# DLRM tower: embedding lookup, pairwise feature products and a three-layer MLP

A Trainium2 kernel in raw Bass, and a series of changes to it. Each change is traced through the code, then its result is given.

Each iteration handles 256 samples as two tiles of 128: GpSimd gathers 18 embedding features per tile, and eight further features are picked by TensorE matmuls of resident tables with one-hot matrices that the Vector engine builds from ids converted on the Scalar engine. Picked and transposed features pass through two alternating `group_ps` banks into `embT` as a high and a low part, and `gram_step` multiplies them into two alternating `gram_ps` buffers. The products are copied to `gram`, transposed to `gramT`, summed into `z`, transposed again into `zT` and fed to three layers whose accumulators share `mlp_ps`; `h2T` and `y_row` lie inside `zT` and `h1T`. TensorE, the Scalar engine and the Vector engine each walk the list `ORDER`, with the second tile's pairs and all layers running one iteration late. Counting semaphores, awaited at values scaled by the iteration number, order all engines and DMAs.

## The inputs

The reference program's inputs, by name, type and shape:

~~~text
r_dense_x: float32 [2048, 128]
ids: int32 [2048, 26]
tbl_0: float32 [125000, 128]
tbl_1: float32 [1000, 128]
tbl_2: float32 [12500, 128]
tbl_3: float32 [12500, 128]
tbl_4: float32 [12500, 128]
tbl_5: float32 [12500, 128]
tbl_6: float32 [12500, 128]
tbl_7: float32 [12500, 128]
tbl_8: float32 [12500, 128]
tbl_9: float32 [1250, 128]
tbl_10: float32 [12500, 128]
tbl_11: float32 [12500, 128]
tbl_12: float32 [1000, 128]
tbl_13: float32 [1000, 128]
tbl_14: float32 [1000, 128]
tbl_15: float32 [1250, 128]
tbl_16: float32 [1000, 128]
tbl_17: float32 [1000, 128]
tbl_18: float32 [1000, 128]
tbl_19: float32 [1250, 128]
tbl_20: float32 [1000, 128]
tbl_21: float32 [1250, 128]
tbl_22: float32 [1000, 128]
tbl_23: float32 [1000, 128]
tbl_24: float32 [1000, 128]
tbl_25: float32 [1000, 128]
W_top1: float32 [479, 512]
b_top1: float32 [512]
W_top2: float32 [512, 256]
b_top2: float32 [256]
W_top3: float32 [256, 1]
~~~

## The kernel

This version passes the check below.

~~~python
from contextlib import ExitStack
import concourse.bass as bass
from concourse import mybir
ALU = mybir.AluOpType
ACT = mybir.ActivationFunctionType
F32 = mybir.dt.float32
F32R = mybir.dt.float32r
I32 = mybir.dt.int32
P = 128
SPARSE = 26
FEATS = SPARSE + 1
FPAD = 32
GSLOTS = FEATS + 1
GCOLS = 2 * GSLOTS - 2
LOW0 = GSLOTS - 1
D = 128
TILE = 128
TPI = 2
NB = TILE * TPI
QUADS = TILE // 4
STEPS = 8
QPS = QUADS // STEPS
GSN = TPI * STEPS
PICKED = [1, 12, 13, 14, 16, 17, 18, 20]
GATHERED = [f for f in range(SPARSE) if f not in PICKED]
NP_, NGA = len(PICKED), len(GATHERED)
SLOTS = GATHERED + [SPARSE] + PICKED
ROWS, CHUNKS = 125, 8
OH_BUFS = 2
HALF = len(PICKED) // 2
T_GROUPS = [range(g, min(g + 4, NGA + 1)) for g in range(0, NGA + 1, 4)]
NT = len(T_GROUPS)
NTURNS = TPI * NT
NGROUPS = NP_ + NTURNS
ORDER = [
    ("pick", 0), ("turn", 0, 0), ("pick", 1), ("turn", 0, 1), ("pick", 2), ("turn", 0, 2), ("pairs", 1),
    ("pick", 3), ("turn", 0, 3), ("pick", 4), ("turn", 0, 4), ("pick", 5), ("turn", 1, 0),
    ("pick", 6), ("turn", 1, 1), ("pick", 7), ("turn", 1, 2), ("layer", 0),
    ("gram", 0, 0), ("gram", 0, 1), ("turn", 1, 3), ("layer", 1), ("gram", 0, 2), ("gram", 0, 3), ("turn", 1, 4), ("layer", 2),
    ("gram", 0, 4), ("gram", 0, 5), ("layer", 3), ("gram", 0, 6), ("gram", 0, 7), ("layer", 4),
    ("gram", 1, 0), ("gram", 1, 1), ("layer", 5), ("gram", 1, 2), ("gram", 1, 3), ("layer", 6),
    ("gram", 1, 4), ("gram", 1, 5), ("pairs", 0), ("gram", 1, 6), ("gram", 1, 7),
]
CONVERT_AT = ("pick", 4)
BANKED = [e for e in ORDER if e[0] in ("pick", "turn")]
TURNS = [e for e in ORDER if e[0] == "turn"]
assert NP_ % 2 == 0 and NGROUPS % 2 == 0 and len(BANKED) == NGROUPS
def steps(first):
    return [e for e in ORDER if not (first and (e[0] == "layer" or e == ("pairs", 1)))]
def group(*what):
    return BANKED.index(what)
def turned(t):
    return group("turn", t, NT - 1) + 1
def pair_blocks():
    return [
        (1, 0, 0, 16, 16, 11),
        (1, 0, 0, 8, 8, 8),
        (1, 0, 16, 8, 24, 3),
        (3, 8, 0, 4, 4, 4),
        (6, 4, 0, 2, 2, 2),
        (1, 0, 24, 2, 26, 1),
        (13, 2, 0, 1, 1, 1),
    ]
def pair_order():
    def row(f, g):
        f, g = sorted((SLOTS[f], SLOTS[g]))
        return f * (FEATS - 1) - f * (f - 1) // 2 + g - f - 1
    return [row(f0 + n * step + r, g0 + n * step + c)
            for blocks, step, f0, rows, g0, cols in pair_blocks()
            for n in range(blocks) for r in range(rows) for c in range(cols)]
NPAIRS = FEATS * (FEATS - 1) // 2
KC = 4
ZPAD = (KC - 1) * P
def dlrm_tower(nc, dense_x, ids, picked_ids, tables, w1_pairs, w1_dense, b1, w2, b2, w3, out):
    B = dense_x.shape[0]
    ITERS = B // NB
    H1 = w1_pairs.shape[1]
    H2 = w2.shape[1]
    O1, O2 = H1 // P, H2 // P
    with ExitStack() as ctx:
        def sb(name, shape, dt=F32):
            return ctx.enter_context(nc.sbuf_tensor(name, shape, dt))
        def sem(name):
            return ctx.enter_context(nc.semaphore(name))
        idx = [sb(f"idx{t}", [P, SPARSE], I32) for t in range(TPI)]
        emb = [sb(f"emb{t}", [P, NGA + 1, D]) for t in range(TPI)]
        HIGH, LOW = 0, 1
        embT = sb("embT", [P, TPI, QUADS, 2, 4, FPAD], F32R)
        table_hi = sb("table_hi", [P, NP_, CHUNKS, D], F32R)
        table_lo = sb("table_lo", [P, NP_, CHUNKS, D], F32R)
        pids = sb("pids", [P, NP_, NB], I32)
        pidf = pids.bitcast(F32)
        onehot = [sb(f"onehot{k}", [P, CHUNKS, NB], F32R) for k in range(OH_BUFS)]
        row_int = sb("row_int", [P, 1], I32)
        row0 = sb("row0", [P, 1])
        dense = [sb(f"dense{t}", [P, D]) for t in range(TPI)]
        grams = sb("grams", [P, 2, GCOLS, FPAD])
        gram = grams[:, 0]
        gramT = grams[:, 1]
        z = sb("z", [P, ZPAD])
        zT = sb("zT", [P, KC, NB])
        h1T = sb("h1T", [P, O1, NB])
        h2T = zT[:, 0:O2, :]
        y_row = h1T[0:1, 0, :]
        w1_sb = sb("w1_sb", [P, KC, H1])
        w2_sb = sb("w2_sb", [P, O1, H2])
        small = sb("small", [P, O2 + O1 + O2])
        w3_sb, b1_sb, b2_sb = small[:, 0:O2], small[:, O2:O2 + O1], small[:, O2 + O1:O2 + O1 + O2]
        ident = sb("ident", [P, P])
        staged = [buf[0:ROWS, at:at + CHUNKS * D] for buf, size in (
            (grams.rearrange("p r x f -> p (r x f)"), 2 * GCOLS * FPAD), (zT.rearrange("p c b -> p (c b)"), KC * NB),
            (h1T.rearrange("p c b -> p (c b)"), O1 * NB), (w1_sb.rearrange("p c n -> p (c n)"), KC * H1),
            (w2_sb.rearrange("p c n -> p (c n)"), O1 * H2))
            for at in range(0, size - CHUNKS * D + 1, CHUNKS * D)][:NP_]
        assert len(staged) == NP_
        group_ps = [ctx.enter_context(nc.psum_tensor(f"group_ps{k}", [P, 512], F32)) for k in range(2)]
        gram_ps = [ctx.enter_context(nc.psum_tensor(f"gram_ps{k}", [P, 2, 512], F32)) for k in range(2)]
        mlp_ps = ctx.enter_context(nc.psum_tensor("mlp_ps", [P, 1024], F32))
        s_weights = sem("s_weights")
        s_zero = sem("s_zero")
        s_zpad = sem("s_zpad")
        s_ident0 = sem("s_ident0")
        s_ident = sem("s_ident")
        s_rows = sem("s_rows")
        s_row0 = sem("s_row0")
        s_staged = [sem(f"s_staged{k}") for k in range(NP_)]
        s_hi = sem("s_hi")
        s_lo = sem("s_lo")
        s_pids = [sem(f"s_pids{h}") for h in range(2)]
        s_pidf = [sem(f"s_pidf{h}") for h in range(2)]
        s_onehot = sem("s_onehot")
        s_ids = [sem(f"s_ids{t}") for t in range(TPI)]
        s_dense = [sem(f"s_dense{t}") for t in range(TPI)]
        s_dense1 = [sem(f"s_dense1{t}") for t in range(TPI)]
        s_gathered = [sem(f"s_gathered{t}") for t in range(TPI)]
        s_gathering = sem("s_gathering")
        s_group = sem("s_group")
        s_out = sem("s_out")
        s_low = sem("s_low")
        s_gram = sem("s_gram")
        s_gout = sem("s_gout")
        s_gramT = sem("s_gramT")
        s_sum = sem("s_sum")
        s_z = sem("s_z")
        s_zt = sem("s_zt")
        s_zT = sem("s_zT")
        s_h1 = sem("s_h1")
        s_h1T = sem("s_h1T")
        s_h2 = sem("s_h2")
        s_h2T = sem("s_h2T")
        s_y = sem("s_y")
        s_yrow = sem("s_yrow")
        s_stored = sem("s_stored")
        ids_t = ids.rearrange("(n p) f -> n p f", p=TILE)
        dense_t = dense_x.rearrange("(n p) d -> n p d", p=TILE)
        out_t = out.rearrange("(n a b) o -> n a (b o)", a=1, b=NB)
        WEIGHT_LOADS = 7
        block = ctx.enter_context(nc.Block())
        @block.sync
        def _(sp):
            def load_ids(i, t):
                sp.dma_start(idx[t][:], ids_t[i * TPI + t]).then_inc(s_ids[t], 16)
            def load_dense(i, t):
                sp.dma_start(emb[t][:, NGA, :], dense_t[i * TPI + t]).then_inc(s_dense[t], 16)
            def load_dense1(i, t):
                sp.dma_start(dense[t][:], dense_t[i * TPI + t]).then_inc(s_dense1[t], 16)
            def load_pids(i, h):
                part = slice(h * HALF, (h + 1) * HALF)
                sp.dma_start(pids[:, part, :], picked_ids[i][part].partition_broadcast(P)).then_inc(s_pids[h], 16)
            def store(i):
                sp.wait_ge(s_yrow, i + 1)
                sp.dma_start(out_t[i], y_row[:]).then_inc(s_stored, 16)
            load_ids(0, 0)
            load_ids(0, 1)
            load_pids(0, 0)
            load_pids(0, 1)
            for k, f in enumerate(PICKED):
                rows = tables[f].rearrange("(p c) d -> p (c d)", c=CHUNKS)
                for p0, p1 in ((0, ROWS // 16 * 16), (ROWS // 16 * 16, ROWS)):
                    sp.dma_start(staged[k][p0:p1, :], rows[p0:p1]).then_inc(s_staged[k], 16)
            load_dense(0, 0)
            load_dense(0, 1)
            sp.wait_ge(s_zero, 2)
            sp.dma_start(w1_sb[:, 0:KC - 2, :],
                         w1_pairs[0:(KC - 2) * P].rearrange("(c p) n -> p c n", p=P)).then_inc(s_weights, 16)
            sp.dma_start(w1_sb[0:NPAIRS - (KC - 2) * P, KC - 2, :], w1_pairs[(KC - 2) * P:NPAIRS]).then_inc(s_weights, 16)
            sp.dma_start(w1_sb[:, KC - 1, :], w1_dense).then_inc(s_weights, 16)
            sp.dma_start(w2_sb[:], w2.rearrange("(c p) n -> p c n", p=P)).then_inc(s_weights, 16)
            with nc.allow_non_contiguous_dma(reason="small vectors"):
                sp.dma_start(w3_sb, w3.rearrange("(c p) n -> p (c n)", p=P)).then_inc(s_weights, 16)
                sp.dma_start(b1_sb, b1.rearrange("(c p) -> p c", p=P)).then_inc(s_weights, 16)
                sp.dma_start(b2_sb, b2.rearrange("(c p) -> p c", p=P)).then_inc(s_weights, 16)
            def alongside(i, first):
                sp.wait_ge(s_gathered[0], i * (16 * NGA) + 16 * NGA)
                load_ids(i + 1, 0)
                if not first:
                    sp.wait_ge(s_zt, i * TPI - 1)
                    load_dense1(i, 0)
                sp.wait_ge(s_onehot, i * NP_ + HALF)
                load_pids(i + 1, 0)
                if not first:
                    sp.wait_ge(s_zt, i * TPI)
                    load_dense1(i, 1)
                sp.wait_ge(s_group, i * NGROUPS + turned(0))
                load_dense(i + 1, 0)
                sp.wait_ge(s_gathered[1], i * (16 * NGA) + 16 * NGA)
                load_ids(i + 1, 1)
                sp.wait_ge(s_onehot, i * NP_ + NP_)
                load_pids(i + 1, 1)
                sp.wait_ge(s_group, i * NGROUPS + turned(1))
                load_dense(i + 1, 1)
                if not first:
                    store(i - 1)
            for t in range(TPI):
                load_dense1(0, t)
            alongside(0, True)
            with sp.Fori(1, ITERS - 1) as i:
                alongside(i, False)
            for t in range(TPI):
                sp.wait_ge(s_zt, (ITERS - 2) * TPI + t + 1)
                load_dense1(ITERS - 1, t)
            store(ITERS - 2)
            store(ITERS - 1)
            sp.wait_ge(s_stored, 16 * ITERS)
        @block.gpsimd
        def _(pool):
            nc.gpsimd.iota(row_int[:], pattern=[[0, 1]], base=0, channel_multiplier=-CHUNKS).then_inc(s_rows, 1)
            nc.gpsimd.memset(ident[:], 0.0).then_inc(s_ident0, 1)
            pool.wait_ge(s_ident0, 1)
            nc.gpsimd.affine_select(out=ident[:], in_=ident[:], compare_op=ALU.not_equal, fill=1.0, base=0,
                                    pattern=[[-1, P]], channel_multiplier=1).then_inc(s_ident, 1)
            def gathers(i, first):
                for t in range(TPI):
                    pool.wait_ge(s_ids[t], i * 16 + 16)
                    if not first:
                        pool.wait_ge(s_group, i * NGROUPS + (turned(t) - NGROUPS))
                    pool.sem_inc(s_gathering, 1)
                    for n, f in enumerate(GATHERED):
                        nc.gpsimd.indirect_dma_start(
                            out=emb[t][:, n, :], out_offset=None, in_=tables[f],
                            in_offset=bass.IndirectOffsetOnAxis(ap=idx[t][:, f:f + 1], axis=0),
                        ).then_inc(s_gathered[t], 16)
            gathers(0, True)
            with pool.Fori(1, ITERS) as i:
                gathers(i, False)
        @block.tensor
        def _(pe):
            pe.wait_ge(s_ident, 1)
            def wait_bank(i, n, first):
                before = BANKED[n - 2]
                if first and n < 2:
                    return
                if before[0] == "turn":
                    pe.wait_ge(s_low, i * NTURNS + (TURNS.index(before) + 1 - (NTURNS if n < 2 else 0)))
                else:
                    pe.wait_ge(s_out, i * NGROUPS + (n - 1))
            def pick(i, k, first):
                n = group("pick", k)
                wait_bank(i, n, first)
                if first:
                    pe.wait_ge(s_lo, k + 1)
                pe.wait_ge(s_onehot, i * NP_ + k + 1)
                for r, part in enumerate((table_hi, table_lo)):
                    for c in range(CHUNKS):
                        mm = pe.matmul(group_ps[n % 2][:, r * NB:(r + 1) * NB], part[0:ROWS, k, c, :],
                                       onehot[k % OH_BUFS][0:ROWS, c, :], start=(c == 0), stop=(c == CHUNKS - 1))
                mm.then_inc(s_group, 1)
            def turn(i, t, g, first):
                n = group("turn", t, g)
                if g == 0:
                    pe.wait_ge(s_gathered[t], i * (16 * NGA) + 16 * NGA)
                    pe.wait_ge(s_dense[t], i * 16 + 16)
                wait_bank(i, n, first)
                for k, f in enumerate(T_GROUPS[g]):
                    mm = pe.transpose(group_ps[n % 2][:, k * P:(k + 1) * P], emb[t][:, f, :], ident[:])
                mm.then_inc(s_group, 1)
            def gram_step(i, t, m, first):
                if m == 0:
                    pe.wait_ge(s_out, i * NGROUPS + max(turned(t), group("pick", NP_ - 1) + 1))
                    pe.wait_ge(s_low, i * NTURNS + TURNS.index(("turn", t, NT - 1)) + 1)
                n = t * STEPS + m
                if not (first and n < 2):
                    pe.wait_ge(s_gout, i * GSN + (n - 1))
                for k in range(QPS):
                    q = m * QPS + k
                    products = gram_ps[n % 2][:, k // 2, (k % 2) * 8 * GSLOTS:(k % 2 + 1) * 8 * GSLOTS]
                    mm = pe.matmul(products.rearrange("p (s r g) -> p r s g", s=4, r=2),
                                   embT[:, t, q, HIGH].rearrange("d s f -> d (s f)"),
                                   embT[:, t, q, :, :, 0:GSLOTS], start=True, stop=True)
                mm.then_inc(s_gram, 1)
            def pairs(i, t):
                pe.wait_ge(s_z, i * TPI + t + 1)
                if t > 0:
                    pe.wait_ge(s_zT, i * TPI + t)
                pe.wait_ge(s_dense1[t], i * 16 + 16)
                for c in range(KC):
                    rows = z[:, c * P:(c + 1) * P] if c < KC - 1 else dense[t][:]
                    mm = pe.transpose(mlp_ps[:, c * P:(c + 1) * P], rows, ident[:])
                mm.then_inc(s_zt, 1)
            def layer1(i, o, first):
                if o == 0:
                    pe.wait_ge(s_zT, i * TPI + TPI)
                elif o == O1 // 2 and not first:
                    pe.wait_ge(s_yrow, i)
                for c in range(KC):
                    mm = pe.matmul(mlp_ps[:, o * NB:(o + 1) * NB], w1_sb[:, c, o * P:(o + 1) * P], zT[:, c, :],
                                   start=(c == 0), stop=(c == KC - 1))
                if o % (O1 // 2) == O1 // 2 - 1:
                    mm.then_inc(s_h1, 1)
            def layer2(i, o):
                if o == 0:
                    pe.wait_ge(s_h1T, i * 2 + 2)
                for c in range(O1):
                    mm = pe.matmul(mlp_ps[:, o * NB:(o + 1) * NB], w2_sb[:, c, o * P:(o + 1) * P], h1T[:, c, :],
                                   start=(c == 0), stop=(c == O1 - 1))
                if o == O2 - 1:
                    mm.then_inc(s_h2, 1)
            def layer3(i):
                pe.wait_ge(s_h2T, i + 1)
                for c in range(O2):
                    mm = pe.matmul(mlp_ps[0:1, 512:512 + NB], w3_sb[:, c:c + 1], h2T[:, c, :],
                                   start=(c == 0), stop=(c == O2 - 1))
                mm.then_inc(s_y, 1)
            def layer(i, part, first):
                if part < O1:
                    layer1(i, part, first)
                elif part < O1 + O2:
                    layer2(i, part - O1)
                else:
                    layer3(i)
            def iteration(i, before, first_mlp=False):
                first = before is None
                for kind, *what in steps(first):
                    if kind == "pick":
                        pick(i, *what, first)
                    elif kind == "turn":
                        turn(i, *what, first)
                    elif kind == "gram":
                        gram_step(i, *what, first)
                    elif kind == "pairs":
                        pairs(i if what == [0] else before, *what)
                    else:
                        layer(before, *what, first_mlp)
            pe.wait_ge(s_zpad, 1)
            iteration(0, None)
            pe.wait_ge(s_weights, 16 * WEIGHT_LOADS)
            iteration(1, 0, True)
            with pe.Fori(2, ITERS) as i:
                iteration(i, i - 1)
            pairs(ITERS - 1, 1)
            for part in range(O1 + O2 + 1):
                layer(ITERS - 1, part, False)
        def gram_view(s, m):
            return gram[32 * s:32 * s + FPAD, :, m * QPS:(m + 1) * QPS].rearrange("f x (h q) -> f h q x", h=2)
        def gram_block(n, s):
            return gram_ps[n % 2][32 * s:32 * s + FPAD, :, 0:16 * GSLOTS].rearrange(
                "f h (q s x) -> f s h q x", s=4, x=2 * GSLOTS)[:, s, :, :, 1:1 + GCOLS]
        def turned_slots(t, g, part):
            slots = T_GROUPS[g]
            return embT[:, t, :, part, :, slots[0]:slots[-1] + 1].rearrange("d q s f -> d f s q")
        def turned_group(t, g):
            k = len(T_GROUPS[g])
            return group_ps[group("turn", t, g) % 2][:, 0:k * P].rearrange("d (f s q) -> d f s q", f=k, s=4)
        @block.scalar
        def _(act):
            def copy(o, x):
                return nc.scalar.activation(o, x, ACT.Copy)
            def convert_ids(i, h):
                act.wait_ge(s_pids[h], i * 16 + 16)
                part = slice(h * HALF, (h + 1) * HALF)
                nc.scalar.activation(pidf[:, part, :], pids[:, part, :], ACT.Identity,
                                     bias=row0[:, 0:1]).then_inc(s_pidf[h], 1)
            act.wait_ge(s_row0, 1)
            convert_ids(0, 0)
            convert_ids(0, 1)
            for k in range(NP_):
                act.wait_ge(s_staged[k], 32)
                copy(table_hi[0:ROWS, k].rearrange("p c d -> p (c d)"), staged[k]).then_inc(s_hi, 1)
            act.wait_ge(s_zero, 2)
            def take_picked(i, k, first):
                n = group("pick", k)
                act.wait_ge(s_group, i * NGROUPS + n + 1)
                if k == 0 and not first:
                    act.wait_ge(s_gram, i * GSN)
                copy(embT.rearrange("d t q r s f -> d r s (t q) f")[:, :, :, :, NGA + 1 + k],
                     group_ps[n % 2].rearrange("d (r s x) -> d r s x", r=2, s=4)).then_inc(s_out, 1)
            def take_turned(i, t, g, first):
                act.wait_ge(s_group, i * NGROUPS + group("turn", t, g) + 1)
                if g == 0 and not first:
                    act.wait_ge(s_gram, i * GSN + (STEPS * (t + 1) - GSN))
                copy(turned_slots(t, g, HIGH), turned_group(t, g)).then_inc(s_out, 1)
            def take_gram(i, t, m, first):
                n = t * STEPS + m
                act.wait_ge(s_gram, i * GSN + n + 1)
                if m == 0 and not (first and t == 0):
                    act.wait_ge(s_gramT, i * TPI + t)
                for s in range(4):
                    last = copy(gram_view(s, m), gram_block(n, s))
                last.then_inc(s_gout, 1)
            def hidden1(i, half, first):
                act.wait_ge(s_h1, i * 2 + half + 1)
                if half == 0 and not first:
                    act.wait_ge(s_stored, i * 16)
                for o in range(half * O1 // 2, (half + 1) * O1 // 2):
                    last = nc.scalar.activation(h1T[:, o, :], mlp_ps[:, o * NB:(o + 1) * NB], ACT.Relu,
                                                bias=b1_sb[:, o:o + 1])
                last.then_inc(s_h1T, 1)
            def hidden2(i):
                act.wait_ge(s_h2, i + 1)
                for o in range(O2):
                    last = nc.scalar.activation(h2T[:, o, :], mlp_ps[:, o * NB:(o + 1) * NB], ACT.Relu,
                                                bias=b2_sb[:, o:o + 1])
                last.then_inc(s_h2T, 1)
            def y_out(i):
                act.wait_ge(s_y, i + 1)
                copy(y_row, mlp_ps[0:1, 512:512 + NB]).then_inc(s_yrow, 1)
            def layer(i, part, first):
                if part in (O1 // 2 - 1, O1 - 1):
                    hidden1(i, part // (O1 // 2), first)
                elif part == O1 + O2 - 1:
                    hidden2(i)
                elif part == O1 + O2:
                    y_out(i)
            def iteration(i, before, first_mlp=False, last=False):
                first = before is None
                if not first:
                    convert_ids(i, 1)
                for kind, *what in steps(first):
                    if kind == "pick":
                        take_picked(i, *what, first)
                    elif kind == "turn":
                        take_turned(i, *what, first)
                    elif kind == "gram":
                        take_gram(i, *what, first)
                    elif kind == "layer":
                        layer(before, *what, first_mlp)
                    if (kind, *what) == CONVERT_AT and not last:
                        convert_ids(i + 1, 0)
            iteration(0, None)
            act.wait_ge(s_weights, 16 * WEIGHT_LOADS)
            iteration(1, 0, True)
            with act.Fori(2, ITERS - 1) as i:
                iteration(i, i - 1)
            iteration(ITERS - 1, ITERS - 2, last=True)
            for part in range(O1 + O2 + 1):
                layer(ITERS - 1, part, False)
        def pair_view(column0, f_in_rows, blocks, step, f0, rows, g0, cols):
            c0, r0 = (g0, f0) if f_in_rows else (f0, g0)
            nc_, nr = (cols, rows) if f_in_rows else (rows, cols)
            at = (column0 + c0) * FPAD + r0
            flat = gramT.rearrange("p x f -> p (x f)")
            if blocks == 1:
                v = gramT[:, column0 + c0:column0 + c0 + nc_, r0:r0 + nr].rearrange("p (n x) f -> p n x f", n=1)
            else:
                size = step * (FPAD + 1)
                whole = flat[:, at:at + (blocks - 1) * size]
                v = bass.AP(tensor=whole.tensor, offset=whole.offset,
                            ap=[list(whole.ap[0]), [size, blocks], [FPAD, nc_], [1, nr]])
            return v.rearrange("p n x f -> p n f x") if f_in_rows else v
        @block.vector
        def _(dve):
            copy = nc.vector.tensor_copy
            dve.wait_ge(s_rows, 1)
            copy(row0[:], row_int[:]).then_inc(s_row0, 1)
            nc.vector.memset(z[:, NPAIRS:ZPAD], 0.0).then_inc(s_zpad, 1)
            def one_hot(i, k, first):
                if k % HALF == 0:
                    dve.wait_ge(s_pidf[k // HALF], i + 1)
                if not (first and k < OH_BUFS):
                    n = group("pick", k - OH_BUFS) if k >= OH_BUFS else group("pick", k - OH_BUFS + NP_) - NGROUPS
                    dve.wait_ge(s_group, i * NGROUPS + (n + 1))
                for c in range(CHUNKS):
                    last = nc.vector.tensor_scalar(onehot[k % OH_BUFS][0:ROWS, c, :], pidf[0:ROWS, k, :],
                                                   float(c), None, ALU.is_equal)
                last.then_inc(s_onehot, 1)
            for k in range(OH_BUFS):
                one_hot(0, k, True)
            for k in range(NP_):
                dve.wait_ge(s_hi, k + 1)
                nc.vector.tensor_tensor(table_lo[0:ROWS, k].rearrange("p c d -> p (c d)"), staged[k],
                                        table_hi[0:ROWS, k].rearrange("p c d -> p (c d)"),
                                        ALU.subtract).then_inc(s_lo, 1)
            dve.wait_ge(s_zpad, 1)
            zeros = z[:, NPAIRS:NPAIRS + FPAD - FEATS]
            zeros = bass.AP(tensor=zeros.tensor, offset=zeros.offset, ap=[
                list(zeros.ap[0]), [0, TPI * QUADS * 2 * 4], [1, FPAD - FEATS]])
            copy(embT.rearrange("d t q r s f -> d (t q r s) f")[:, :, FEATS:FPAD], zeros).then_inc(s_zero, 1)
            dve.wait_ge(s_lo, NP_)
            nc.vector.memset(w1_sb[64:P, KC - 2, :], 0.0).then_inc(s_zero, 1)
            def low_part(i, t, g):
                n = group("turn", t, g)
                dve.wait_ge(s_out, i * NGROUPS + n + 1)
                nc.vector.tensor_tensor(turned_slots(t, g, LOW), turned_group(t, g), turned_slots(t, g, HIGH),
                                        ALU.subtract).then_inc(s_low, 1)
            def compress(i, t, first):
                dve.wait_ge(s_gout, i * GSN + STEPS * (t + 1))
                if not (first and t == 0):
                    dve.wait_ge(s_z, i * TPI + t)
                nc.vector.transpose(gramT.rearrange("p x f -> p (x f)"),
                                    gram.rearrange("p x q -> p (x q)")).then_inc(s_gramT, 1)
                dve.wait_ge(s_gramT, i * TPI + t + 1)
                if not (first and t == 0):
                    dve.wait_ge(s_zt, i * TPI + t)
                for term in range(2):
                    at = 0
                    for blocks, step, f0, rows, g0, cols in pair_blocks():
                        n = blocks * rows * cols
                        pair = z[:, at:at + n].rearrange("p (n r c) -> p n r c", n=blocks, r=rows)
                        rectangle = (blocks, step, f0, rows, g0, cols)
                        if term == 0:
                            last = nc.vector.tensor_tensor(pair, pair_view(-1, True, *rectangle),
                                                           pair_view(LOW0, True, *rectangle), ALU.add)
                        else:
                            last = nc.vector.tensor_tensor(pair, pair, pair_view(LOW0, False, *rectangle), ALU.add)
                        at += n
                    if term == 0:
                        last.then_inc(s_sum, 1)
                        dve.wait_ge(s_sum, i * TPI + t + 1)
                last.then_inc(s_z, 1)
            def pairs_out(i, t, first):
                dve.wait_ge(s_zt, i * TPI + t + 1)
                if t == 0 and not first:
                    dve.wait_ge(s_y, i)
                copy(zT[:, :, t * TILE:(t + 1) * TILE],
                     mlp_ps[:, 0:KC * P].rearrange("p (c b) -> p c b", c=KC)).then_inc(s_zT, 1)
            def iteration(i, before, last=False):
                first = before is None
                for kind, *what in steps(first):
                    if kind == "pick":
                        k = what[0] + OH_BUFS
                        if k < NP_:
                            one_hot(i, k, first)
                        elif not last:
                            one_hot(i + 1, k - NP_, False)
                    elif kind == "turn":
                        low_part(i, *what)
                    elif kind == "pairs":
                        pairs_out(i if what == [0] else before, *what, first)
                    elif kind == "gram" and what[1] == STEPS - 1:
                        compress(i, what[0], first)
            iteration(0, None)
            with dve.Fori(1, ITERS - 1) as i:
                iteration(i, i - 1)
            iteration(ITERS - 1, ITERS - 2, last=True)
            pairs_out(ITERS - 1, 1, False)
def kernel(**inputs):
    import numpy as np
    import concourse.bacc as bacc
    from concourse.bass_utils import run_bass_kernel_spmd
    nc = bacc.Bacc("TRN2", target_bir_lowering=False, num_devices=1)
    w1 = np.asarray(inputs["W_top1"])
    arrays = {
        "dense_x": inputs["r_dense_x"], "ids": inputs["ids"],
        "picked_ids": np.asarray(inputs["ids"]).reshape(-1, TPI, 4, QUADS, SPARSE)[..., PICKED].transpose(
            0, 4, 2, 1, 3).reshape(-1, NP_, NB),
        **{f"tbl_{f}": inputs[f"tbl_{f}"] for f in range(SPARSE)},
        "w1_pairs": w1[np.array(pair_order())], "w1_dense": w1[NPAIRS:],
        "b1": inputs["b_top1"], "w2": inputs["W_top2"], "b2": inputs["b_top2"], "w3": inputs["W_top3"],
    }
    arrays = {k: np.ascontiguousarray(v) for k, v in arrays.items()}
    ap = {k: nc.dram_tensor(k, v.shape, mybir.dt.from_np(v.dtype), kind="ExternalInput").ap()
          for k, v in arrays.items()}
    out = nc.dram_tensor("y", (arrays["ids"].shape[0], 1), F32, kind="ExternalOutput").ap()
    dlrm_tower(nc, ap["dense_x"], ap["ids"], ap["picked_ids"], [ap[f"tbl_{f}"] for f in range(SPARSE)],
               ap["w1_pairs"], ap["w1_dense"], ap["b1"], ap["w2"], ap["b2"], ap["w3"], out)
    r = run_bass_kernel_spmd(nc, [arrays], core_ids=[0])
    return r.results[0]["y"]
~~~

## The check

Each version is built for the chip and then run in the instruction-level simulator with its race detector on. The run must end, and the outputs must be finite and agree with the reference within bounds. A version can fail by a data race (a PSUM bank conflict among them), a semaphore race, a deadlock, NaN or inf, wrong values, a read of memory that it has not written, or a refusal by the build. The simulator fills memory that was never written with NaN and refuses most reads of bytes that still belong to an earlier tile.

## Change 1, to the kernel above

This one passes the check and is taken as given; a later change starts from it.

~~~diff
--- before.py
+++ after.py
@@ -46,7 +46,7 @@
 TURNS = [e for e in ORDER if e[0] == "turn"]
 assert NP_ % 2 == 0 and NGROUPS % 2 == 0 and len(BANKED) == NGROUPS
 def steps(first):
-    return [e for e in ORDER if not (first and (e[0] == "layer" or e == ("pairs", 1)))]
+    return [e for e in ORDER if not (first and (e[0] == "layer" or e in (("pairs", 1), ("add", 1), ("ids", 1))))]
 def group(*what):
     return BANKED.index(what)
 def turned(t):
@@ -139,6 +139,7 @@
         s_low = sem("s_low")
         s_gram = sem("s_gram")
         s_gout = sem("s_gout")
+        s_gout_dve = sem("s_gout_dve")
         s_gramT = sem("s_gramT")
         s_sum = sem("s_sum")
         s_z = sem("s_z")
~~~

## Change 2, on top of change 1

~~~diff
--- before.py
+++ after.py
@@ -33,15 +33,17 @@
 NTURNS = TPI * NT
 NGROUPS = NP_ + NTURNS
 ORDER = [
-    ("pick", 0), ("turn", 0, 0), ("pick", 1), ("turn", 0, 1), ("pick", 2), ("turn", 0, 2), ("pairs", 1),
-    ("pick", 3), ("turn", 0, 3), ("pick", 4), ("turn", 0, 4), ("pick", 5), ("turn", 1, 0),
-    ("pick", 6), ("turn", 1, 1), ("pick", 7), ("turn", 1, 2), ("layer", 0),
-    ("gram", 0, 0), ("gram", 0, 1), ("turn", 1, 3), ("layer", 1), ("gram", 0, 2), ("gram", 0, 3), ("turn", 1, 4), ("layer", 2),
-    ("gram", 0, 4), ("gram", 0, 5), ("layer", 3), ("gram", 0, 6), ("gram", 0, 7), ("layer", 4),
-    ("gram", 1, 0), ("gram", 1, 1), ("layer", 5), ("gram", 1, 2), ("gram", 1, 3), ("layer", 6),
-    ("gram", 1, 4), ("gram", 1, 5), ("pairs", 0), ("gram", 1, 6), ("gram", 1, 7),
+    ("pick", 0), ("ids", 1), ("onehot", 2), ("turn", 0, 0), ("pick", 1), ("add", 1), ("onehot", 3), ("turn", 0, 1),
+    ("pick", 2), ("onehot", 4), ("turn", 0, 2), ("pick", 3), ("onehot", 5), ("turn", 0, 3), ("pairs", 1),
+    ("pick", 4), ("onehot", 6), ("turn", 0, 4), ("layer", 0), ("pick", 5), ("onehot", 7), ("turn", 1, 0),
+    ("pick", 6), ("onehot", 0), ("turn", 1, 1), ("ids", 0), ("pick", 7), ("onehot", 1), ("turn", 1, 2),
+    ("gram", 0, 0), ("gram", 0, 1), ("turn", 1, 3), ("layer", 1), ("gram", 0, 2), ("gram", 0, 3), ("turn", 1, 4),
+    ("gram", 0, 4), ("gram", 0, 5), ("layer", 2), ("gram", 0, 6), ("gram", 0, 7), ("layer", 3),
+    ("gram", 1, 0), ("gram", 1, 1), ("layer", 4), ("add", 0), ("gram", 1, 2), ("gram", 1, 3), ("layer", 5),
+    ("gram", 1, 4), ("gram", 1, 5), ("layer", 6), ("gram", 1, 6), ("gram", 1, 7), ("pairs", 0),
 ]
-CONVERT_AT = ("pick", 4)
+GRAM_SHARES = [2] * STEPS + [1] * STEPS
+NSHARES = sum(map(bool, GRAM_SHARES))
 BANKED = [e for e in ORDER if e[0] in ("pick", "turn")]
 TURNS = [e for e in ORDER if e[0] == "turn"]
 assert NP_ % 2 == 0 and NGROUPS % 2 == 0 and len(BANKED) == NGROUPS
@@ -282,6 +284,8 @@
                 n = t * STEPS + m
                 if not (first and n < 2):
                     pe.wait_ge(s_gout, i * GSN + (n - 1))
+                    if GRAM_SHARES[(n - 2) % GSN]:
+                        pe.wait_ge(s_gout_dve, i * NSHARES + (sum(map(bool, GRAM_SHARES[:(n - 2) % GSN + 1])) - (NSHARES if n < 2 else 0)))
                 for k in range(QPS):
                     q = m * QPS + k
                     products = gram_ps[n % 2][:, k // 2, (k % 2) * 8 * GSLOTS:(k % 2 + 1) * 8 * GSLOTS]
@@ -340,7 +344,7 @@
                         gram_step(i, *what, first)
                     elif kind == "pairs":
                         pairs(i if what == [0] else before, *what)
-                    else:
+                    elif kind == "layer":
                         layer(before, *what, first_mlp)
             pe.wait_ge(s_zpad, 1)
             iteration(0, None)
@@ -395,7 +399,7 @@
                 act.wait_ge(s_gram, i * GSN + n + 1)
                 if m == 0 and not (first and t == 0):
                     act.wait_ge(s_gramT, i * TPI + t)
-                for s in range(4):
+                for s in range(4 - GRAM_SHARES[n]):
                     last = copy(gram_view(s, m), gram_block(n, s))
                 last.then_inc(s_gout, 1)
             def hidden1(i, half, first):
@@ -424,8 +428,6 @@
                     y_out(i)
             def iteration(i, before, first_mlp=False, last=False):
                 first = before is None
-                if not first:
-                    convert_ids(i, 1)
                 for kind, *what in steps(first):
                     if kind == "pick":
                         take_picked(i, *what, first)
@@ -435,7 +437,9 @@
                         take_gram(i, *what, first)
                     elif kind == "layer":
                         layer(before, *what, first_mlp)
-                    if (kind, *what) == CONVERT_AT and not last:
+                    elif kind == "ids" and what == [1]:
+                        convert_ids(i, 1)
+                    elif kind == "ids" and not last:
                         convert_ids(i + 1, 0)
             iteration(0, None)
             act.wait_ge(s_weights, 16 * WEIGHT_LOADS)
@@ -493,12 +497,22 @@
                 dve.wait_ge(s_out, i * NGROUPS + n + 1)
                 nc.vector.tensor_tensor(turned_slots(t, g, LOW), turned_group(t, g), turned_slots(t, g, HIGH),
                                         ALU.subtract).then_inc(s_low, 1)
-            def compress(i, t, first):
+            def take_gram_share(i, t, m, first):
+                n = t * STEPS + m
+                dve.wait_ge(s_gram, i * GSN + n + 1)
+                if m == 0 and not (first and t == 0):
+                    dve.wait_ge(s_gramT, i * TPI + t)
+                for s in range(4 - GRAM_SHARES[n], 4):
+                    last = copy(gram_view(s, m), gram_block(n, s))
+                last.then_inc(s_gout_dve, 1)
+            def turn_gram(i, t, first):
                 dve.wait_ge(s_gout, i * GSN + STEPS * (t + 1))
+                dve.wait_ge(s_gout_dve, i * NSHARES + sum(map(bool, GRAM_SHARES[:STEPS * (t + 1)])))
                 if not (first and t == 0):
                     dve.wait_ge(s_z, i * TPI + t)
                 nc.vector.transpose(gramT.rearrange("p x f -> p (x f)"),
                                     gram.rearrange("p x q -> p (x q)")).then_inc(s_gramT, 1)
+            def add_terms(i, t, first):
                 dve.wait_ge(s_gramT, i * TPI + t + 1)
                 if not (first and t == 0):
                     dve.wait_ge(s_zt, i * TPI + t)
@@ -537,12 +551,19 @@
                         low_part(i, *what)
                     elif kind == "pairs":
                         pairs_out(i if what == [0] else before, *what, first)
-                    elif kind == "gram" and what[1] == STEPS - 1:
-                        compress(i, what[0], first)
+                    elif kind == "gram":
+                        t, m = what
+                        if GRAM_SHARES[t * STEPS + m]:
+                            take_gram_share(i, t, m, first)
+                        if m == STEPS - 1:
+                            turn_gram(i, t, first)
+                    elif kind == "add":
+                        add_terms(i if what == [0] else before, *what, first)
             iteration(0, None)
             with dve.Fori(1, ITERS - 1) as i:
                 iteration(i, i - 1)
             iteration(ITERS - 1, ITERS - 2, last=True)
+            add_terms(ITERS - 1, 1, False)
             pairs_out(ITERS - 1, 1, False)
 def kernel(**inputs):
     import numpy as np
~~~

The change gives the Vector engine a share of the `gram` copies, splits `compress` into `turn_gram` and a later `add_terms`, and reorders `ORDER` with explicit `ids` entries. Two things are to be checked: whether `s_gout` and `s_gout_dve` together cover every reuse of `gram_ps` and the transpose of `gram`, and whether `one_hot`, still driven by `pick`, and `convert_ids` wait on each other without a cycle.

`GRAM_SHARES` has 16 nonzero entries, so `NSHARES` is 16. The Scalar engine copies blocks 0-1 in tile 0 and 0-2 in tile 1; the Vector engine copies the rest. Block `s` is partitions 32s to 32s+31 of both `gram_ps` and `gram`, so the engines may share a bank but never a quadrant, which the Trainium skill's page "PSUM — Partial Sum Buffer" reports as clean. Past steps 0 and 1 of iteration 0, `gram_step` n waits for 16i + n - 1 on both counts, which covers step n - 2, the last user of `gram_ps[n % 2]`. `turn_gram` waits for 16i + 8(t + 1) on both, so all four blocks are in `gram`; it also waits for `s_z` before overwriting `gramT`.

At `pick` 6, `one_hot(i + 1, 0)` needs `s_pidf[0]` at i + 2, from `("ids", 0)` behind `("turn", 1, 1)`. That turn needs `s_low` at 10i + 6, reached at `("turn", 1, 0)`, and the load needs `s_onehot` at 8i + 4. At `pick` 2, `one_hot(i, 4)` needs `("ids", 1)`, whose load needs `s_onehot` at 8i. Both counts precede the waiting call, so no cycle forms.

Verdict: it passes the check.

Result: the version passed the check.

## Change 3, on top of change 2

~~~diff
--- before.py
+++ after.py
@@ -33,16 +33,17 @@
 NTURNS = TPI * NT
 NGROUPS = NP_ + NTURNS
 ORDER = [
-    ("pick", 0), ("ids", 1), ("onehot", 2), ("turn", 0, 0), ("pick", 1), ("add", 1), ("onehot", 3), ("turn", 0, 1),
-    ("pick", 2), ("onehot", 4), ("turn", 0, 2), ("pick", 3), ("onehot", 5), ("turn", 0, 3), ("pairs", 1),
-    ("pick", 4), ("onehot", 6), ("turn", 0, 4), ("layer", 0), ("pick", 5), ("onehot", 7), ("turn", 1, 0),
-    ("pick", 6), ("onehot", 0), ("turn", 1, 1), ("ids", 0), ("pick", 7), ("onehot", 1), ("turn", 1, 2),
-    ("gram", 0, 0), ("gram", 0, 1), ("turn", 1, 3), ("layer", 1), ("gram", 0, 2), ("gram", 0, 3), ("turn", 1, 4),
-    ("gram", 0, 4), ("gram", 0, 5), ("layer", 2), ("gram", 0, 6), ("gram", 0, 7), ("layer", 3),
+    ("pick", 0), ("ids", 1), ("onehot", 2), ("pick", 1), ("turn", 0, 0), ("onehot", 3),
+    ("pick", 2), ("add", 1), ("turn", 0, 1), ("onehot", 4), ("pick", 3), ("turn", 0, 2), ("onehot", 5), ("pairs", 1),
+    ("pick", 4), ("turn", 0, 3), ("onehot", 6), ("pick", 5), ("turn", 0, 4), ("onehot", 7), ("layer", 0), ("pick", 6),
+    ("pick", 7),
+    ("gram", 0, 0), ("gram", 0, 1), ("turn", 1, 0), ("ids", 0), ("gram", 0, 2), ("turn", 1, 1), ("layer", 1), ("onehot", 0),
+    ("gram", 0, 3), ("gram", 0, 4), ("turn", 1, 2), ("gram", 0, 5), ("turn", 1, 3), ("layer", 2), ("onehot", 1),
+    ("gram", 0, 6), ("gram", 0, 7), ("turn", 1, 4), ("layer", 3),
     ("gram", 1, 0), ("gram", 1, 1), ("layer", 4), ("add", 0), ("gram", 1, 2), ("gram", 1, 3), ("layer", 5),
     ("gram", 1, 4), ("gram", 1, 5), ("layer", 6), ("gram", 1, 6), ("gram", 1, 7), ("pairs", 0),
 ]
-GRAM_SHARES = [2] * STEPS + [1] * STEPS
+GRAM_SHARES = [1] * STEPS + [1] * STEPS
 NSHARES = sum(map(bool, GRAM_SHARES))
 BANKED = [e for e in ORDER if e[0] in ("pick", "turn")]
 TURNS = [e for e in ORDER if e[0] == "turn"]
@@ -402,6 +403,10 @@
                 for s in range(4 - GRAM_SHARES[n]):
                     last = copy(gram_view(s, m), gram_block(n, s))
                 last.then_inc(s_gout, 1)
+            def pairs_out(i, t, first):
+                act.wait_ge(s_zt, i * TPI + t + 1)
+                copy(zT[:, :, t * TILE:(t + 1) * TILE],
+                     mlp_ps[:, 0:KC * P].rearrange("p (c b) -> p c b", c=KC)).then_inc(s_zT, 1)
             def hidden1(i, half, first):
                 act.wait_ge(s_h1, i * 2 + half + 1)
                 if half == 0 and not first:
@@ -437,6 +442,8 @@
                         take_gram(i, *what, first)
                     elif kind == "layer":
                         layer(before, *what, first_mlp)
+                    elif kind == "pairs":
+                        pairs_out(i if what == [0] else before, *what, first)
                     elif kind == "ids" and what == [1]:
                         convert_ids(i, 1)
                     elif kind == "ids" and not last:
@@ -447,6 +454,7 @@
             with act.Fori(2, ITERS - 1) as i:
                 iteration(i, i - 1)
             iteration(ITERS - 1, ITERS - 2, last=True)
+            pairs_out(ITERS - 1, 1, False)
             for part in range(O1 + O2 + 1):
                 layer(ITERS - 1, part, False)
         def pair_view(column0, f_in_rows, blocks, step, f0, rows, g0, cols):
@@ -532,25 +540,16 @@
                         last.then_inc(s_sum, 1)
                         dve.wait_ge(s_sum, i * TPI + t + 1)
                 last.then_inc(s_z, 1)
-            def pairs_out(i, t, first):
-                dve.wait_ge(s_zt, i * TPI + t + 1)
-                if t == 0 and not first:
-                    dve.wait_ge(s_y, i)
-                copy(zT[:, :, t * TILE:(t + 1) * TILE],
-                     mlp_ps[:, 0:KC * P].rearrange("p (c b) -> p c b", c=KC)).then_inc(s_zT, 1)
             def iteration(i, before, last=False):
                 first = before is None
                 for kind, *what in steps(first):
-                    if kind == "pick":
-                        k = what[0] + OH_BUFS
-                        if k < NP_:
-                            one_hot(i, k, first)
+                    if kind == "onehot":
+                        if what[0] >= OH_BUFS:
+                            one_hot(i, *what, first)
                         elif not last:
-                            one_hot(i + 1, k - NP_, False)
+                            one_hot(i + 1, *what, False)
                     elif kind == "turn":
                         low_part(i, *what)
-                    elif kind == "pairs":
-                        pairs_out(i if what == [0] else before, *what, first)
                     elif kind == "gram":
                         t, m = what
                         if GRAM_SHARES[t * STEPS + m]:
@@ -564,7 +563,6 @@
                 iteration(i, i - 1)
             iteration(ITERS - 1, ITERS - 2, last=True)
             add_terms(ITERS - 1, 1, False)
-            pairs_out(ITERS - 1, 1, False)
 def kernel(**inputs):
     import numpy as np
     import concourse.bacc as bacc
~~~

The change reorders `ORDER`, drives `one_hot` from `onehot` entries, evens `GRAM_SHARES`, and moves `pairs_out` to the Scalar engine without its `s_y` wait. Two things are to be checked: whether every read of `h2T` by `layer3` is finished before `pairs_out` overwrites `zT`, and whether the waits in `wait_bank`, `one_hot` and `gram_step` can all be met in the new order.

`h2T` is `zT[:, 0:O2, :]`, and `layer3` increments `s_y` on its last read of it. In iteration i the Scalar engine meets `("layer", 6)` before `("pairs", 0)`; there `y_out(i - 1)` waits for `s_y` at i. `pairs_out(i, 0)` stands behind that wait on the same queue, so the reads are over. `pairs_out(i, 1)` writes the other columns in iteration i + 1, before `hidden2(i)` refills `h2T`. In iteration 0 `zT` held `staged[3]`, and `act.wait_ge(s_zero, 2)` follows its last reader through `dve.wait_ge(s_lo, NP_)`.

Picks 6 and 7 are now groups 11 and 12, and `("turn", 1, 0)` is 13. `wait_bank` asks pick 7 for `s_low` 10i + 5 and that turn for `s_out` 18i + 12, both from earlier entries. Each `onehot` entry k follows the pick that frees its buffer and precedes the pick k that uses it, which for k = 0 and 1 is the next iteration's; `("ids", 1)` precedes `onehot` 4 and `("ids", 0)` precedes `onehot` 0. `gram_step` needs `s_out` 18i + 13 and `s_low` 10i + 5 for tile 0, 18i + 18 and 10i + 10 for tile 1, all listed ahead. No wait points forward in the list.

Verdict: it passes the check.

Result: the version passed the check.

## Change 4, to the kernel above

~~~diff
--- before.py
+++ after.py
@@ -434,7 +434,9 @@
                         take_gram(i, *what, first)
                     elif kind == "layer":
                         layer(before, *what, first_mlp)
-                    if (kind, *what) == CONVERT_AT and not last:
+                    elif kind == "ids" and what == [1]:
+                        convert_ids(i, 1)
+                    elif kind == "ids" and not last:
                         convert_ids(i + 1, 0)
             iteration(0, None)
             act.wait_ge(s_weights, 16 * WEIGHT_LOADS)
~~~

The change replaces the Scalar engine's `CONVERT_AT` test with branches that call `convert_ids` on `ids` entries. Two things are to be checked: whether `ORDER` supplies the entries that make `convert_ids(i + 1, 0)` run once per iteration so that `s_pidf[0]` reaches what `one_hot` awaits, and whether `convert_ids(i, 1)` runs exactly once for each load of `pids`.

The tuples of `ORDER` begin with `pick`, `turn`, `pairs`, `layer` or `gram`; none begins with `ids`. Neither new branch is ever taken, so the only conversion of half 0 is `convert_ids(0, 0)` ahead of the iterations, and `s_pidf[0]` stays at 1. At `("pick", 6)` of iteration 0 the Vector engine computes k = 8 and calls `one_hot(1, 0, False)`, whose `dve.wait_ge(s_pidf[k // HALF], i + 1)` asks for 2.

The Vector engine stops there with six low parts done. TensorE still completes pick 6, `("turn", 1, 1)` and pick 7, which brings `s_group` to 15. `("turn", 1, 2)` is group 15 and reuses the bank of `("turn", 1, 1)`, so `wait_bank` asks for `s_low` at 7 and gets 6. The Scalar engine waits in `take_turned` for `s_group` at 16. Its remaining program has no increment of `s_pidf[0]`, so all three stand for good.

The second half is in order: `convert_ids(i, 1)` opens each later iteration, one call per load, and the dead branch adds none. These three engines never reach iteration 1.

Verdict: it deadlocks.

Result: the version deadlocked.

~~~text
DeadlockException: Deadlock detected!
simulate(): machine quiescent with 25 timeline(s) still parked — deadlock:
  core 0 I-1598: parked on SemWait { wait: SyncWait { sync_type: semaphore, id: 131, ant_name: Some("s_group"), wait_mode: sem_ge_imm, wait_value: Some(16), wait_reg: None }, receive_overhead_ns: 8 }
  core 0 I-1600: parked on DeviceAcquire { device: Engine { engine: Activation, component: WAIT_STAGE }, role: OTHER, parts: DeviceParts { mask: 65535, mode: 0 } }
  core 0 I-1601: parked on DeviceAcquire { device: Engine { engine: Activation, component: WAIT_STAGE }, role: OTHER, parts: DeviceParts { mask: 65535, mode: 0 } }
  core 0 I-1602: parked on DeviceAcquire { device: Engine { engine: Activation, component: WAIT_STAGE }, role: OTHER, parts: DeviceParts { mask: 65535, mode: 0 } }
[cut]
~~~
